# A change to a kernel

A Trainium2 kernel in raw Bass. Each change is traced through the code before it is run; then its result is given, and at the end why.

## The inputs

From the reference program:

~~~python
kernel_name = 'mk_macaron_d4_jaxref_r8_8a83c4'
~~~

The reference program's inputs, by name, type and shape:

~~~text
L0_attn_x: float32 [8, 512, 128]
L0_attn_Wqkv: float32 [384, 128]
L0_attn_bqkv: float32 [384]
L0_attn_Wr: float32 [257, 8]
L0_attn_br: float32 [257]
L0_ffn_gate_w: float32 [8, 128]
L0_ffn_experts_gate_up: float32 [8, 352, 128]
L0_ffn_experts_down: float32 [8, 128, 176]
L0_ffn_shared_gate_w: float32 [352, 128]
L0_ffn_shared_up_w: float32 [352, 128]
L0_ffn_shared_down_w: float32 [128, 352]
L0_ffn_shared_expert_gate_w: float32 [1, 128]
L1_attn_Wq: float32 [128, 128]
L1_attn_Wk: float32 [128, 128]
L1_attn_Wv: float32 [128, 1024]
L1_attn_Wo: float32 [1024, 128]
L1_ffn_in_proj_w: float32 [384, 128]
L1_ffn_in_proj_b: float32 [384]
L1_ffn_out_w: float32 [128, 128]
L1_ffn_out_b: float32 [128]
L1_ffn_ln1_g: float32 [128]
L1_ffn_ln1_b: float32 [128]
L1_ffn_router_w: float32 [8, 128]
L1_ffn_router_b: float32 [8]
L1_ffn_w1: float32 [8, 128, 128]
L1_ffn_b1: float32 [8, 128]
L1_ffn_w2: float32 [8, 128, 128]
L1_ffn_b2: float32 [8, 128]
L1_ffn_ln2_g: float32 [128]
L1_ffn_ln2_b: float32 [128]
L2_attn_Wq: float32 [128, 128]
L2_attn_Wv: float32 [128, 128]
L2_attn_Wc: float32 [128, 128]
L2_attn_Wp1: float32 [128, 128]
L2_attn_Wp2: float32 [128, 128]
L2_attn_identity: float32 [128]
L2_ffn_router_w: float32 [8, 128]
L2_ffn_expert_fc: float32 [8, 128, 512]
L2_ffn_expert_proj: float32 [8, 128, 512]
L3_attn_Wq: float32 [16, 8, 128]
L3_attn_bq: float32 [16, 8]
L3_attn_Wk: float32 [16, 8, 128]
L3_attn_bk: float32 [16, 8]
L3_attn_Wv: float32 [16, 8, 128]
L3_attn_bv: float32 [16, 8]
L3_attn_Wo: float32 [128, 128]
L3_attn_bo: float32 [128]
L3_ffn_router_w: float32 [64, 128]
L3_ffn_w_gate: float32 [64, 128, 96]
L3_ffn_w_up: float32 [64, 128, 96]
L3_ffn_w_down: float32 [64, 96, 128]
L3_ffn_ws_gate_up: float32 [128, 192]
L3_ffn_ws_down: float32 [96, 128]
~~~

## The kernel

This version passes the check below. Parts that the changes do not touch are left out, as marked.

~~~python
import numpy as np
import concourse.bass as bass
from concourse import mybir
from contextlib import ExitStack
F32 = mybir.dt.float32
BF16 = mybir.dt.bfloat16
U32 = mybir.dt.uint32
I32 = mybir.dt.int32
ALU = mybir.AluOpType
ACT = mybir.ActivationFunctionType
AX = mybir.AxisListType
NB, T, D = 8, 512, 128
N = NB * T
TILES = T // 128
HEADS, HD = 16, 8
BIG = 1e30
class PoolDmaCount:
    def __init__(self, sem, base):
        self.sem, self.base = sem, base
    def wait(self, eng, n):
        eng.wait_ge(self.sem, self.base + n)
# ... lines 22 to 30 left out
    def sb(self, name, shape, dt=F32):
        return self.ctx.enter_context(self.nc.sbuf_tensor(f"{self.name}_{name}", shape, dt))
    def ps(self, name, shape=(128, 512), dt=F32):
        return self.ctx.enter_context(self.nc.psum_tensor(f"{self.name}_{name}", list(shape), dt))
    def sem(self, name):
        s = self.ctx.enter_context(self.nc.semaphore(f"{self.name}_{name}"))
        self.sems.append(s)
        return s
# ... lines 39 to 74 left out
def bc(ap, n):
    return ap.unsqueeze(2).to_broadcast([ap.shape[0], ap.shape[1], n])
def prep(nc, name, W, src, xnt, xn=None, permuted=False, affine=None, route=None, eps=1e-5):
    with Stage(nc, name) as st:
# ... lines 79 to 86 left out
        ident = st.sb("ident", [128, 128])
# ... lines 88 to 91 left out
        kind = route and route["kind"]
        if route:
            E, R, G = route["experts"], route["rows"], route["parts"]
            wr = st.sb("wr", [128, R])
# ... lines 96 to 98 left out
            psL = st.ps("psL")
            psG = [st.ps(f"psG{i}") for i in range(4)]
            lg = st.sb("lg", [128, AT, R])
            mx = st.sb("mx", [128, AT])
            ex = st.sb("ex", [128, AT, E])
            sm = st.sb("sm", [128, AT])
            ri = st.sb("ri", [128, AT])
# ... lines 106 to 118 left out
        const_in = st.sem("const_in")
# ... lines 120 to 132 left out
        shifted = st.sem("shifted")
        exps_done = st.sem("exps_done")
# ... lines 135 to 139 left out
        with nc.Block() as block:
# ... lines 141 to 174 left out
            def _(v):
# ... lines 176 to 179 left out
                def link(ins, done=0):
                    STEPS[0] += 1
                    ins.then_inc(dve, 1)
                    v.wait_ge(dve, done + STEPS[0])
                    v.sem_inc(paced, 1)
# ... lines 185 to 219 left out
                L = psL[:, 0:AT * R].rearrange("p (k e) -> p k e", k=AT)
# ... lines 221 to 319 left out
def moe(nc, name, W, kind, X, xnt, table, hn=None, permuted=False):
# ... lines 321 to 325 left out
    with Stage(nc, name) as st:
# ... lines 327 to 330 left out
        xT = st.sb("xT", [128, 2, T])
# ... lines 332 to 357 left out
        const_in = st.sem("const_in")
# ... lines 359 to 363 left out
        up_done = st.sem("up_done")
# ... lines 365 to 378 left out
        with nc.Block() as block:
# ... lines 380 to 418 left out
            def _(pe):
# ... lines 420 to 432 left out
                def up(b, s, c):
                    m = rows[c]
                    pe.wait_ge(mid_done, b * C + c + 1)
                    if kind == "L2":
                        if c % 4 == 0:
                            pe.wait_ge(masked, b * 8 + c // 4 + 3)
                        pe.matmul(psG[c % 2][:], w1[:, c * 128:(c + 1) * 128], xm[:, c // 4 % 2],
                                  start=True, stop=True).then_inc(up_done, 1)
                        return
                    pe.matmul(psG[c % 2][0:m], w1[:, c * 128:c * 128 + m], xT[:, s], start=True, stop=True)
                    if kind == "L0":
                        pe.matmul(psU[c % 2][0:m], wu[:, c * 128:c * 128 + m], xT[:, s], start=True, stop=True)
                    rep(b, s, c, m).then_inc(up_done, 1)
# ... lines 446 to 520 left out
                    def link(ins):
                        STEPS[0] += 1
                        ins.then_inc(dve, 1)
                        v.wait_ge(dve, i * PER + STEPS[0])
                        v.sem_inc(paced, 1)
# ... lines 526 to 587 left out
def attention(nc, name, W, kind, xnt, S, X, out):
# ... lines 589 to 594 left out
    added = kind in ("rel", "causal")
# ... lines 596 to 606 left out
    with Stage(nc, name) as st:
        ident = st.sb("ident", [128, 128])
# ... lines 609 to 613 left out
        xT = st.sb("xT", [128, 2, T])
# ... lines 615 to 645 left out
        ri = st.sb("ri", [128, 2, HEADS])
# ... lines 647 to 654 left out
        if kind in ("causal", "block"):
# ... lines 656 to 672 left out
        const_in = st.sem("const_in")
# ... lines 674 to 709 left out
            def link(ins):
                STEPS[0] += 1
                ins.then_inc(step, 1)
                eng.wait_ge(step, STEPS[1] + STEPS[0])
                eng.sem_inc(paced, 1)
# ... lines 715 to 732 left out
        with nc.Block() as block:
# ... lines 734 to 817 left out
            def _(pe):
# ... lines 819 to 847 left out
                def pair(i, last):
                    for s in range(2):
# ... lines 850 to 867 left out
                        def scores(u):
# ... lines 869 to 885 left out
                            if split:
                                L = width(it)
# ... lines 888 to 984 left out
            def _(a):
# ... lines 986 to 1010 left out
                def pair(i, last):
                    for s in range(2):
# ... lines 1013 to 1017 left out
                        for u in range(U):
# ... lines 1019 to 1028 left out
                            else:
                                L = width(it)
# ... lines 1031 to 1042 left out
            def _(v):
# ... lines 1044 to 1082 left out
                def pair(i, last):
                    STEPS = [0]
                    def link(ins):
                        STEPS[0] += 1
                        ins.then_inc(dve, 1)
                        v.wait_ge(dve, i * PER + STEPS[0])
                    for s in range(2):
# ... lines 1090 to 1094 left out
                        def lowest(u):
                            it, h = divmod(u, PERT)
                            L = width(it)
# ... lines 1098 to 1186 left out
def heads_attention(nc, name, W, key, xnt, X, SPREAD):
# ... lines 1188 to 1196 left out
        kind = TASK.get(i)
        if kind in ("q", "k", "v"):
# ... lines 1199 to 1202 left out
        if kind in ("t", "o", "y"):
# ... lines 1204 to 1211 left out
    both = NS - LEAD
# ... lines 1213 to 1218 left out
    with Stage(nc, name) as st:
        ident = st.sb("ident", [128, 128])
# ... lines 1221 to 1231 left out
        xT = st.sb("xT", [128, 2, T])
# ... lines 1233 to 1241 left out
        mx = st.sb("mx", [128, 2, TILES, 4])
# ... lines 1243 to 1247 left out
        ri = st.sb("ri", [128, 2, HEADS])
# ... lines 1249 to 1253 left out
        const_in = st.sem("const_in")
        filled = st.sem("filled")
# ... lines 1256 to 1281 left out
        with nc.Block() as block:
            @block.sync
            def _(sp):
# ... lines 1285 to 1305 left out
                def lay(name, s, slot):
                    return SPREAD[name][s].rearrange("(g r c) (m t) -> r g (c m) t", g=4, c=HD, m=4)[slot]
# ... lines 1308 to 1356 left out
                def link(ins):
                    steps[0] += 1
                    ins.then_inc(pool_step, 1)
                    pool.wait_ge(pool_step, steps[0])
# ... lines 1361 to 1550 left out
                def link(ins):
                    steps[0] += 1
                    ins.then_inc(dve_step, 1)
                    v.wait_ge(dve_step, steps[0])
# ... lines 1555 to 1606 left out
def positions(nc, name, W, X, S):
    UNITS, K = 8, 4
# ... lines 1609 to 1611 left out
    LOTS, AT = 2, 16
# ... lines 1613 to 1620 left out
        for kind, u in (("o", w - 2), ("y", w + TURN), ("h", w - 3), ("l", w - 3)):
            if live(u):
                used[kind, u] = len(used)
    with Stage(nc, name) as st:
        ident = st.sb("ident", [128, 128])
# ... lines 1626 to 1635 left out
        wr = st.sb("wr", [128, 8])
# ... lines 1637 to 1642 left out
        shift = st.sb("shift", [128, UNITS, K])
# ... lines 1644 to 1654 left out
        mx = st.sb("mx", [128, 2, K, HEADS])
        sh = st.sb("sh", [128, 2, K, 8, HEADS])
        e = st.sb("e", [128, 2, K, 8, HEADS])
        sm = st.sb("sm", [128, 2, K, HEADS])
        ri = st.sb("ri", [128, 2, K, HEADS])
# ... lines 1660 to 1664 left out
        lg = st.sb("lg", [128, UNITS * K, 8])
        lm = st.sb("lm", [128, UNITS * K])
        ex = st.sb("ex", [128, UNITS * K, 8])
# ... lines 1668 to 1679 left out
        const_in = st.sem("const_in")
# ... lines 1681 to 1696 left out
        shifted = st.sem("shifted")
# ... lines 1698 to 1707 left out
        h_done = st.sem("h_done")
# ... lines 1709 to 1754 left out
                def link(ins):
                    steps[0] += 1
                    ins.then_inc(pool_step, 1)
                    pool.wait_ge(pool_step, steps[0])
# ... lines 1759 to 1960 left out
                def link(ins):
                    steps[0] += 1
                    ins.then_inc(dve_step, 1)
                    v.wait_ge(dve_step, steps[0])
# ... lines 1965 to 2073 left out
        ident = st.sb("ident", [128, 128])
# ... lines 2075 to 2088 left out
        const_in = st.sem("const_in")
# ... lines 2090 to 2178 left out
def scan_attention(nc, name, W, xnt, X, PT):
    LEVELS = 9
    size = [513] + [256 >> k for k in range(LEVELS)]
    with Stage(nc, name) as st:
# ... lines 2183 to 2189 left out
        xT = st.sb("xT", [128, 2, T])
# ... lines 2191 to 2205 left out
        def add(left, right, out, m, need):
            nb = min(NB, max(1, T // m))
            for b0 in range(0, NB, nb):
                combines.append((left[:, b0:b0 + nb], right[:, b0:b0 + nb], out[:, b0:b0 + nb], nb, m, need))
# ... lines 2210 to 2225 left out
        const_in = st.sem("const_in")
# ... lines 2227 to 2239 left out
        combined = st.sem("combined")
# ... lines 2241 to 2247 left out
        with nc.Block() as block:
# ... lines 2249 to 2278 left out
            def _(pe):
# ... lines 2280 to 2302 left out
                for n, (left, right, _, nb, m, need) in enumerate(combines):
# ... lines 2304 to 2307 left out
                    if ahead:
                        pe.wait_ge(combined, ahead)
# ... lines 2310 to 2327 left out
            def _(a):
                a.wait_ge(eps_set, 1)
                with a.Fori(0, NB) as b:
                    a.wait_ge(q_ready, b + 1)
                    a.copy(seq[:, bass.ds(b, 1), 1:513], psP[0][:].unsqueeze(1)).then_inc(q_copied, 1)
# ... lines 2333 to 2343 left out
            def _(v):
# ... lines 2345 to 2350 left out
                for n, (_, _, out, nb, m, _) in enumerate(combines):
                    c = nb * m
                    if n == DOWN:
                        v.wait_ge(combined, DOWN)
# ... lines 2355 to 2358 left out
                    if n >= 2:
                        v.wait_ge(combined, n - 1)
                    v.reciprocal(rinv[:, n % 2, 0:c], root[:, n % 2, 0:c]).then_inc(inverted, 1)
                    v.wait_ge(inverted, n + 1)
                    v.tensor_tensor(out, psZ[n % 2][:, 0:c].rearrange("p (b m) -> p b m", b=nb),
                                    rinv[:, n % 2, 0:c].rearrange("p (b m) -> p b m", b=nb), ALU.mult).then_inc(combined, 1)
                v.wait_ge(combined, CN)
                with v.Fori(0, NB // 2) as i:
                    for s in range(2):
# ... lines 2368 to 2372 left out
                        stored[s].wait(v, i * 64)
# ... lines 2374 to 2377 left out
EX, FX, CAP = 64, 96, 64
ROWX = D + EX
def capacity_moe(nc, name, W, X, full, XW, SLOT):
    AT = N // 128
    GROUPS, GT = 4, 8
# ... lines 2383 to 2388 stand in the diff
        wsg = st.sb("wsg", [128, 2 * FX])
        wsd = st.sb("wsd", [FX, D])
        ramp = st.sb("ramp", [128, HALF])
        slot_no = st.sb("slot_no", [EX, CAP])
# ... lines 2393 to 2395 left out
        xT = st.sb("xT", [128, NB, T])
# ... lines 2397 to 2401 left out
        mx = st.sb("mx", [128, 2, TILES])
        lg = st.sb("lg", [128, 2, TILES, EX])
        ex = st.sb("ex", [128, 2, TILES, EX])
        v8 = st.sb("v8", [128, 2, TILES, 8])
        left = st.sb("left", [128, 2, TILES, 128])
        sm = st.sb("sm", [128, 2, TILES])
        ri = st.sb("ri", [128, 2, TILES])
        order = [st.sb(f"order{j}", [128, HALF]) for j in range(2)]
        top = st.sb("top", [128, CAP])
        both = [st.sb(f"both{j}", [EX, 2 * CAP]) for j in range(2)]
# ... lines 2412 to 2415 left out
        hs = st.sb("hs", [FX, 2, T])
        idxf = st.sb("idxf", [128, PAIRS])
        idxi = st.sb("idxi", [128, PAIRS], I32)
        twice = st.sb("twice", [128, PAIRS])
        away = st.sb("away", [128, PAIRS])
        adds = st.sb("adds", [128, PAIRS], I32)
        same = st.sb("same", [128, PAIRS, 128])
        xg = st.sb("xg", [128, 4, ROWX])
        xgT = st.sb("xgT", [128, 2, 128])
        wgu = st.sb("wgu", [128, 4, 2, 2, FX])
        wd = st.sb("wd", [FX, 4, 2, D])
        wv = st.sb("wv", [128, 4])
# ... lines 2428 to 2434 stand in the diff
        psG = st.ps("psG")
        psU = st.ps("psU")
        psO = st.ps("psO")
        psZ = st.ps("psZ")
        psH, psY, psC = [psG, psU], [psO, psM], [psZ, psL]
        const_in = st.sem("const_in")
# ... lines 2441 to 2450 left out
        shifted = st.sem("shifted")
        exps_done = st.sem("exps_done")
# ... lines 2453 to 2469 left out
        rows_in = [st.sem(f"rows_in{c}") for c in range(PAIRS // CHUNK)]
# ... lines 2471 to 2473 left out
        gathered = [st.pool_dma_sem(16 * len(range(s, PAIRS, 3))) for s in range(3)]
        added = st.pool_dma_sem(16 * PAIRS)
# ... lines 2476 to 2478 left out
        up_done = st.sem("up_done")
        silu_done = st.sem("silu_done")
        h_done = st.sem("h_done")
        down_done = st.sem("down_done")
        y_done = st.sem("y_done")
        combined = st.sem("combined")
        z_done = st.sem("z_done")
# ... lines 2486 to 2488 left out
        with nc.Block() as block:
            @block.sync
            def _(sp):
# ... lines 2492 to 2494 left out
                sp.dma_start(wr[:], W["L3_router"]).then_inc(const_in, 16)
# ... lines 2496 to 2499 left out
                sp.dma_start(slot_no[:], W["iota8"][0:EX, 0:CAP]).then_inc(later_in, 16)
# ... lines 2501 to 2527 left out
            def _(pool):
# ... lines 2529 to 2534 left out
                def gather(q):
# ... lines 2536 to 2539 left out
                    pool.indirect_dma_start(out=xg[:, q % 4], out_offset=None, in_=XW,
                                            in_offset=bass.IndirectOffsetOnAxis(ap=idxi[:, q:q + 1], axis=0)
                                            ).then_inc(gathered[q % 3].sem, 16)
                def add(q):
# ... lines 2544 to 2550 stand in the diff
                for q in range(3):
# ... lines 2552 to 2561 stand in the diff
                pe.wait_ge(const_in, 16 * NCN)
                def turn(b):
                    pe.wait_ge(normed, b // 2 + 1)
# ... lines 2565 to 2568 left out
                    ins.then_inc(turned, 1)
                def logits(b):
                    pe.wait_ge(turned_taken, b + 1)
# ... lines 2572 to 2579 stand in the diff
                    if b >= 1:
                        pe.wait_ge(order_kept, b)
                    wide = EX if b < NB // 2 else 2 * EX
                    for k in range(TILES):
                        ins = pe.transpose(psM[0:wide, k * 128:(k + 1) * 128], left[:, b % 2, k, 0:wide], ident[:])
                    ins.then_inc(left_turned, 1)
                def shared(b):
                    if b >= 1:
                        pe.wait_ge(shared_mult, b)
                    pe.matmul(psG[0:FX], wsg[:, 0:FX], xT[:, b], start=True, stop=True)
                    pe.matmul(psU[0:FX], wsg[:, FX:2 * FX], xT[:, b], start=True, stop=True).then_inc(shared_ready, 1)
                def shared_down(b):
                    pe.wait_ge(shared_mult, b + 1)
                    if b >= 1:
                        pe.wait_ge(residual, b)
                    for k in range(TILES):
# ... lines 2596 to 2608 stand in the diff
                    if b + 1 < NB:
                        shared(b + 1)
                    shared_down(b)
                pe.wait_ge(halves_done, 1)
                pe.matmul(psZ[0:EX, 0:CAP], ident[:, EX:2 * EX], top[:], start=True, stop=True).then_inc(second_moved, 1)
                pe.wait_ge(listed, 1)
                pe.transpose(psZ[:, 0:EX], tok[:].rearrange("e a c -> e (a c)"), ident[0:EX, 0:EX]).then_inc(list_turned, 1)
                pe.wait_ge(idx_done, 1)
                def pair_turn(q):
                    gathered[q % 3].wait(pe, 16 * (q // 3 + 1))
                    if q >= 2:
                        pe.wait_ge(pair_taken, q - 1)
                    pe.transpose(psX[q % 2][:, 0:128], xg[:, q % 4, 0:D], ident[:]).then_inc(pair_turned, 1)
                def up(q):
                    pe.wait_ge(pair_taken, q + 1)
                    pe.wait_ge(w_in[q % 4], 32 * (q // 4 + 1))
                    if q >= 2:
                        pe.wait_ge(h_done, q - 1)
                    for w in range(2):
                        for a in range(2):
                            at = w * 128 + a * CAP
                            ins = pe.matmul(psH[q % 2][0:FX, at:at + CAP], wgu[:, q % 4, a, w], xgT[:, q % 2, a * CAP:(a + 1) * CAP],
                                            start=True, stop=True)
                    ins.then_inc(up_done, 1)
                def down(q):
                    pe.wait_ge(h_done, q + 1)
# ... lines 2635 to 2640 left out
                def combine(q):
                    pe.wait_ge(same_done, q // CHUNK + 1)
                    pe.wait_ge(y_done, q + 1)
                    if q >= 2:
# ... lines 2645 to 2658 stand in the diff
                    if b < NB:
                        a.wait_ge(turned, b + 1)
                        a.copy(xT[:, b], psX[b % 2][:]).then_inc(turned_taken, 1)
                    if b >= 1:
                        a.wait_ge(shifted, b)
                        if b >= 3:
                            a.wait_ge(chosen, b - 2)
                        a.activation(ex[:, (b - 1) % 2], lg[:, (b - 1) % 2], ACT.Exp).then_inc(exps_done, 1)
                for b in range(NB):
                    a.wait_ge(shared_ready, b + 1)
                    if b >= 2:
# ... lines 2670 to 2690 stand in the diff
                def link(ins):
                    steps[0] += 1
                    ins.then_inc(dve, 1)
                    v.wait_ge(dve, steps[0])
# ... lines 2695 to 2705 left out
                def norm(g):
                    v.wait_ge(rstd_done, g + 1)
                    for k in range(g * GT, (g + 1) * GT):
                        ins = v.tensor_scalar(rw[:, k, 0:D], x[:, k], mv[:, k, 0:1], rstd[:, k:k + 1],
                                              ALU.subtract, ALU.mult)
                    ins.then_inc(normed, 1)
# ... lines 2712 to 2718 stand in the diff
                    v.tensor_tensor(lg[:, s], L, bc(mx[:, s], EX), ALU.subtract).then_inc(shifted, 1)
                def choose(b):
                    s = b % 2
                    at = 0 if b < NB // 2 else EX
                    v.wait_ge(exps_done, b + 1)
                    for k in range(TILES):
                        ins = v.max(v8[:, s, k], ex[:, s, k])
                    link(ins)
                    if b >= 2:
                        v.wait_ge(left_turned, b - 1)
                    for k in range(TILES):
                        ins = v.match_replace(left[:, s, k, at:at + EX], v8[:, s, k], ex[:, s, k], -1.0)
                    ins.then_inc(left_done, 1)
                    link(v.tensor_reduce(sm[:, s], v8[:, s], AX.X, ALU.add))
                    link(v.reciprocal(ri[:, s], sm[:, s]))
                    v.wait_ge(left_done, b + 1)
                    wt = rw[:, batch(b), D:ROWX]
                    link(v.scalar_tensor_tensor(out=wt, in0=left[:, s, :, at:at + EX], scalar=0.0, in1=ex[:, s],
                                                op0=ALU.is_lt, op1=ALU.mult))
                    v.tensor_tensor(wt, wt, bc(ri[:, s], EX), ALU.mult).then_inc(chosen, 1)
                def keep(b):
                    r = slice(0, EX) if b < NB // 2 else slice(EX, 2 * EX)
                    c = slice(b % (NB // 2) * T, (b % (NB // 2) + 1) * T)
                    v.wait_ge(left_turned, b + 1)
                    v.scalar_tensor_tensor(out=order[0][r, c], in0=psM[r], scalar=0.0, in1=ramp[r, c],
                                           op0=ALU.is_lt, op1=ALU.mult).then_inc(order_kept, 1)
                def shared_h(b):
                    v.wait_ge(shared_silu, b + 1)
                    v.tensor_tensor(hs[:, b % 2], sg[:, b % 2], psU[0:FX], ALU.mult).then_inc(shared_mult, 1)
                def shared_sum(b):
                    v.wait_ge(shared_out, b + 1)
                    v.scalar_tensor_tensor(out=x[:, batch(b)], in0=psO[:].rearrange("p (k d) -> p k d", k=TILES), scalar=0.5,
# ... lines 2751 to 2769 stand in the diff
                    ins = v.max(part, order[c % 2][:])
                    if c == CAP // 8 - 1:
# ... lines 2772 to 2779 left out
                v.tensor_copy(both[0][:, 0:CAP], top[0:EX])
# ... lines 2781 to 2802 left out
                for c in range(PAIRS // CHUNK):
                    q = slice(c * CHUNK, (c + 1) * CHUNK)
                    v.wait_ge(rows_in[c], 16)
                    v.tensor_tensor(same[:, q], same[:, q], bc(idxf[:, q], 128), ALU.is_equal).then_inc(same_done, 1)
                v.wait_ge(same_done, PAIRS // CHUNK)
# ... lines 2808 to 2812 left out
                for q in range(-1, PAIRS + 2):
                    if 0 <= q < PAIRS:
                        gathered[q % 3].wait(v, 16 * (q // 3 + 1))
# ... lines 2816 to 2819 left out
                        v.wait_ge(silu_done, q + 1)
                        if q >= 2:
                            v.wait_ge(down_done, q - 1)
                        v.tensor_tensor(h[:, q % 2], su[:, q % 2], psH[q % 2][0:FX, 128:256], ALU.mult).then_inc(h_done, 1)
                    if 0 <= q - 1 < PAIRS:
                        v.wait_ge(down_done, q)
                        v.wait_ge(picked, q)
                        if q - 1 >= 2:
                            v.wait_ge(combined, q - 2)
# ... lines 2829 to 2831 left out
def relative_attention(nc, name, W, xnt, X, PR, SPREAD):
# ... lines 2833 to 2848 left out
        kind, b = EVEN.get(n % SLOTS), n // SLOTS
# ... lines 2850 to 2865 left out
    with Stage(nc, name) as st:
        ident = st.sb("ident", [128, 128])
# ... lines 2868 to 2884 left out
        xT = st.sb("xT", [128, T])
# ... lines 2886 to 2898 left out
        mx = st.sb("mx", [128, 2, 2, 4])
# ... lines 2900 to 2905 left out
        ri = st.sb("ri", [128, 2, HEADS])
# ... lines 2907 to 2910 left out
        const_in = st.sem("const_in")
# ... lines 2912 to 2950 left out
        def lay(key, s, slot):
            return SPREAD[key][s].rearrange("(g r c) (m t) -> r g (c m) t", g=4, c=HD, m=4)[slot]
# ... lines 2953 to 2955 left out
        with nc.Block() as block:
# ... lines 2957 to 3042 left out
                def link(ins):
                    steps[0] += 1
                    ins.then_inc(pool_step, 1)
                    pool.wait_ge(pool_step, steps[0])
# ... lines 3047 to 3318 left out
            def _(v):
                steps = [0]
                def link(ins):
                    steps[0] += 1
                    ins.then_inc(dve_step, 1)
                    v.wait_ge(dve_step, steps[0])
# ... lines 3325 to 3352 left out
                def highest(n, pair):
# ... lines 3354 to 3361 left out
                    for e in range(2):
                        g = 2 * pair + e
                        v.tensor_tensor_reduce(out=t[:, n % 4, g], in0=psR[ring["S", n, pair] % RING][:, e], in1=pos[:, it, g],
                                               scale=1.0, scalar=-3e38, op0=ALU.add, op1=ALU.max,
                                               accum_out=mx[:, n // 2 % 2, n % 2, g:g + 1]).then_inc(max_done, 1)
# ... lines 3367 to 3407 left out
NCON = {"L0": 4, "L1": 7, "L2": 3}
BLOCKS = N // 128 + 7
SORTED = BLOCKS * 128
SROW = 132
WROW = {"L1": 392, "L2": 1024}
PARTS = (0, 8, 40, 80, 81)
PACK = 113
def sorted_moe(nc, name, W, kind, X, S, full):
# ... lines 3416 to 3422 stand in the diff
        tri = st.sb("tri", [128, 128])
        pack = st.sb("pack", [128, PACK])
# ... lines 3425 to 3447 left out
        xT = st.sb("xT", [128, 2, 128])
        h = st.sb("h", [128, 2, 512])
        ys = st.sb("ys", [128, BLOCKS, D])
        if normed_here:
            x = st.sb("x", [128, AT, D])
            kept = st.sb("kept", [128, 2, 512])
            wr = st.sb("wr", [128, 8])
            yT = st.sb("yT", [128, 2, 512])
            stats = st.sb("stats", [128, AT, 6])
            mv = st.sb("mv", [128, AT, 2])
# ... lines 3458 to 3468 stand in the diff
            eid = st.sb("eid", [128, AT])
            gb = st.sb("gb", [128, 2, D])
            stats = st.sb("stats", [128, BLOCKS, 6])
            mv = st.sb("mv", [128, BLOCKS, 2])
            vare = st.sb("vare", [128, BLOCKS])
            rstd = st.sb("rstd", [128, BLOCKS])
            half = st.sb("half", [128, BLOCKS])
        psX = [st.ps(f"psX{i}") for i in range(2)]
        psH = [st.ps(f"psH{i}") for i in range(2)]
        psO = [st.ps(f"psO{i}") for i in range(2)]
        psL = st.ps("psL")
        psR = st.ps("psR")
        const_in = st.sem("const_in")
        x_in = [st.sem(f"x_in{g}") for g in range(GROUPS)]
        filled = st.sem("filled")
# ... lines 3484 to 3486 left out
        rstd_done = st.sem("rstd_done")
        normed = st.sem("normed")
# ... lines 3489 to 3496 stand in the diff
        which_done = st.sem("which_done")
        scattered = st.pool_dma_sem(16 * (AT + BLOCKS))
# ... lines 3499 to 3501 left out
        xs_in = [st.sem(f"xs_in{n}") for n in range(len(LOTS))]
# ... lines 3503 to 3505 left out
        up_done = st.sem("up_done")
# ... lines 3507 to 3511 left out
        NCN = 4 if normed_here else 6
        R8, STEP, JOTA, PCOL, TID = PARTS
        lot_of = [n for n, (a, z) in enumerate(LOTS) for j in range(a, z)]
        def block_rows(j):
            return S["XS"][j * 128:(j + 1) * 128]
# ... lines 3517 to 3540 stand in the diff
                    sp.dma_start(xs[:, a:z], S["XS"][a * 128:z * 128].rearrange("(j p) c -> p j c", p=128)
                                 ).then_inc(xs_in[n], 16)
            @block.gpsimd
            def _(pool):
# ... lines 3545 to 3549 left out
                def add(j):
                    pool.indirect_dma_start(out=full, out_offset=bass.IndirectOffsetOnAxis(ap=xi[:, j:j + 1], axis=0),
                                            in_=ys[:, j], in_offset=None, compute_op=ALU.add).then_inc(scattered.sem, 16)
# ... lines 3553 to 3558 left out
                pool.wait_ge(filled, 16)
                for g in range(GROUPS):
# ... lines 3561 to 3564 left out
                    for k in range(g * GT, (g + 1) * GT):
                        pool.indirect_dma_start(out=S["XS"], out_offset=bass.IndirectOffsetOnAxis(ap=sloti[:, k:k + 1], axis=0),
                                                in_=rows[:, k], in_offset=None).then_inc(scattered.sem, 16)
# ... lines 3568 to 3580 left out
                if normed_here:
                    pool.wait_ge(y_done, BLOCKS)
                    add(BLOCKS - 1)
                else:
                    pool.wait_ge(y_done, len(LOTS))
                    for j in range(*LOTS[-1]):
                        add(j)
                scattered.wait(pool, 16 * (AT + BLOCKS))
            @block.tensor
            def _(pe):
# ... lines 3591 to 3621 left out
                def up(j):
                    pe.wait_ge(block_taken, j + 1)
                    pe.wait_ge(first_laid, j + 1)
                    if j >= 2:
                        pe.wait_ge(act_done, j - 1)
                    for c in range(4 if kind == "L2" else 1):
                        ins = pe.matmul(psH[j % 2][:, c * 128:(c + 1) * 128], wg[:, j % 4, c * 128:(c + 1) * 128], xT[:, j % 2],
                                        start=True, stop=True)
                    ins.then_inc(up_done, 1)
# ... lines 3631 to 3645 left out
                for j in range(BLOCKS):
                    up(j)
                    if j + 2 < BLOCKS:
# ... lines 3649 to 3651 left out
                down(BLOCKS - 1)
            @block.scalar
            def _(a):
                if normed_here:
                    for q in range(8):
                        a.wait_ge(turned, q + 1)
# ... lines 3658 to 3665 stand in the diff
                        a.wait_ge(up_done, j - 1)
                    a.copy(xT[:, j % 2], psX[j % 2][:, 0:128]).then_inc(block_taken, 1)
                def lay(j):
                    e = a.value_load(which[0:1, j:j + 1], min_val=0, max_val=7)
                    if j >= 4:
                        a.wait_ge(down_done, j - 3)
                    a.copy(wg[:, j % 4, 0:CUT], wall[:, bass.ds(e, 1), 0:CUT].rearrange("p o c -> p (o c)")
                           ).then_inc(first_laid, 1)
                a.wait_ge(which_done, 1)
                a.wait_ge(w_in, 16)
                lay(0)
# ... lines 3677 to 3679 left out
                for j in range(BLOCKS):
                    a.wait_ge(up_done, j + 1)
                    if kind == "L2":
                        if j >= 2:
                            a.wait_ge(squared, j - 1)
                        a.activation(kept[:, j % 2], psH[j % 2][:], ACT.Relu).then_inc(act_done, 1)
# ... lines 3686 to 3699 left out
                if kind == "L2":
                    a.wait_ge(down_done, BLOCKS)
                    a.mul(ys[:, BLOCKS - 1], psO[(BLOCKS - 1) % 2][:, 0:D], 0.5).then_inc(y_done, 1)
            @block.vector
            def _(v):
                steps = [0]
                def link(ins):
                    steps[0] += 1
                    ins.then_inc(dve, 1)
                    v.wait_ge(dve, steps[0])
                if normed_here:
# ... lines 3711 to 3721 left out
                    def norm(g):
                        v.wait_ge(rstd_done, g + 1)
                        for k in range(g * GT, (g + 1) * GT):
                            ins = v.tensor_scalar(rows[:, k, 0:D], x[:, k], mv[:, k, 0:1], rstd[:, k:k + 1],
                                                  ALU.subtract, ALU.mult)
# ... lines 3727 to 3729 left out
                    link(v.tensor_copy(rows[:, :, D:SROW], bc(pack[:, TID:TID + AT], SROW - D)))
# ... lines 3731 to 3733 left out
                        norm(g - 1)
                    norm(GROUPS - 1)
# ... lines 3736 to 3748 stand in the diff
                else:
                    v.wait_ge(const_in, 16 * NCN)
                    v.wait_ge(set_done, 4)
                    link(v.tensor_scalar(gb[:], gb[:], 0.5, None, ALU.mult))
                    v.tensor_tensor(gt[:], pack[:, JOTA:JOTA + 8].unsqueeze(1).to_broadcast([128, AT, 8]), bc(eid[:], 8),
                                    ALU.is_equal).then_inc(chosen, 1)
                    link(v.tensor_copy(rows[:, :, D:SROW], bc(pack[:, TID:TID + AT], SROW - D)))
# ... lines 3756 to 3775 left out
                link(v.tensor_tensor(past[:], cblk[:].unsqueeze(1).to_broadcast([128, BLOCKS, 8]),
                                     bc(pack[:, JOTA:JOTA + BLOCKS], 8), ALU.is_le))
                link(v.tensor_reduce(eb[:], past[:], AX.X, ALU.add))
                v.tensor_scalar(which[:], eb[0:1], 7.0, None, ALU.min).then_inc(which_done, 1)
                def lay(j):
                    if j < BLOCKS:
                        e = v.value_load(which[0:1, j:j + 1], min_val=0, max_val=7)
                        if j >= 4:
                            v.wait_ge(down_done, j - 3)
                        v.tensor_copy(wg[:, j % 4, CUT:WR], wall[:, bass.ds(e, 1), CUT:WR].rearrange("p o c -> p (o c)")
                                      ).then_inc(second_laid, 1)
                v.wait_ge(which_done, 1)
# ... lines 3788 to 3793 stand in the diff
                    if kind == "L2":
                        for j in range(a, z):
                            v.wait_ge(act_done, j + 1)
                            if j >= 2:
                                v.wait_ge(down_done, j - 1)
                            v.tensor_tensor(h[:, j % 2], kept[:, j % 2], kept[:, j % 2], ALU.mult).then_inc(squared, 1)
# ... lines 3800 to 3814 stand in the diff
                            ins = v.tensor_scalar(ys[:, j], ys[:, j], mv[:, j, 0:1], rstd[:, j:j + 1], ALU.subtract, ALU.mult)
                        link(ins)
# ... lines 3817 to 3864 left out
def program(nc, W, out, stages):
    full = nc.dram_tensor("X", [N + SORTED, D], F32).ap()
    X = full[0:N]
    S = {
        "Xfull": full,
        "XW": nc.dram_tensor("XW", [N + CAP, ROWX], F32).ap(),
        "SLOT": nc.dram_tensor("SLOT", [EX, CAP], F32).ap(),
        "PT": nc.dram_tensor("PT", [2, 128, 128], F32).ap(),
        "XNT": nc.dram_tensor("XNT", [D, N], F32).ap(),
        "XN": nc.dram_tensor("XN", [N, D], F32).ap(),
        "H": nc.dram_tensor("H", [N, D], F32).ap(),
        "Y": nc.dram_tensor("Y", [N, D], F32).ap(),
        "PR": nc.dram_tensor("PR", [16, 128 * RW + 128], F32).ap(),
        "SPREAD": {key: [nc.dram_tensor(f"SPREAD_{key}{s}", [128, 4 * (T // 2 if key[0] == "r" else T)], BF16).ap()
                         for s in range(2)] for key in ("q", "lA", "lB", "rA", "rB")},
        "XS": nc.dram_tensor("XS", [SORTED, SROW], F32).ap(),
        "EID": nc.dram_tensor("EID", [128, N // 128], F32).ap(),
        "GT": nc.dram_tensor("GT", [27, N], F32).ap(),
# ... lines 3883 to 3891 left out
def layout(inputs):
    f = np.float32
    I = {k: np.asarray(v) for k, v in inputs.items()}
# ... lines 3895 to 3928 left out
    def pack(tid):
# ... lines 3930 to 3990 left out
    wr, br = I["L0_attn_Wr"], I["L0_attn_br"]
# ... lines 3992 to 4034 left out
    arrays, W = {}, {}
    for name, a in layout(inputs).items():
        arrays[f"in_{name}_dram"] = a
        W[name] = nc.dram_tensor(f"in_{name}_dram", a.shape, mybir.dt.from_np(a.dtype), kind="ExternalInput").ap()
# ... lines 4039 to 4042 left out
~~~

## The check

Each version is built for the chip and then run in the instruction-level simulator with its race detector on. The run must end, and the outputs must be finite and agree with the reference within bounds. A version can fail by a data race, a semaphore race, a deadlock, NaN or inf, wrong values, a read of memory that it has not written, or a refusal by the build. The simulator fills memory that was never written with NaN and refuses most reads of bytes that still belong to an earlier tile.

## Change 1, to the kernel above

~~~diff
--- before.py
+++ after.py
@@ -2383,6 +2383,7 @@
     PAIRS = EX // 2
     HALF = N // 2
     CHUNK = 8
+    ZS = 6
     with Stage(nc, name) as st:
         ident = st.sb("ident", [128, 128])
         wr = st.sb("wr", [128, EX])
@@ -2428,7 +2429,7 @@
         su = st.sb("su", [FX, 2, 128])
         h = st.sb("h", [FX, 2, 128])
         y = st.sb("y", [128, 2, D])
-        z = st.sb("z", [128, 4, D])
+        z = st.sb("z", [128, ZS, D])
         psX = [st.ps(f"psX{i}") for i in range(2)]
         psL = st.ps("psL")
         psM = st.ps("psM")
@@ -2544,7 +2545,7 @@
                     pool.wait_ge(z_done, q + 1)
                     added.wait(pool, 16 * q)
                     pool.indirect_dma_start(out=full, out_offset=bass.IndirectOffsetOnAxis(ap=adds[:, q:q + 1], axis=0),
-                                            in_=z[:, q % 4], in_offset=None, compute_op=ALU.add).then_inc(added.sem, 16)
+                                            in_=z[:, q % ZS], in_offset=None, compute_op=ALU.add).then_inc(added.sem, 16)
                 pool.wait_ge(idx_done, 1)
                 pool.wait_ge(xw_stored, 16 * NB)
                 pool.wait_ge(later_in, 16 * NLATER)
@@ -2552,10 +2553,11 @@
                     gather(q)
                 pool.wait_ge(adds_done, 1)
                 pool.wait_ge(x_stored, 16 * NB)
-                for q in range(PAIRS):
+                for q in range(PAIRS + 2):
                     if q + 3 < PAIRS:
                         gather(q + 3)
-                    add(q)
+                    if q >= 2:
+                        add(q - 2)
                 added.wait(pool, 16 * PAIRS)
             @block.tensor
             def _(pe):
@@ -2572,8 +2574,7 @@
                     if b >= 2:
                         pe.wait_ge(shifted, b - 1)
                     for k in range(TILES):
-                        at = (b % 2 * TILES + k) * EX
-                        ins = pe.matmul(psL[:, at:at + EX], xT[:, b, k * 128:(k + 1) * 128], wr[:], start=True, stop=True)
+                        ins = pe.matmul(psC[b % 2][:, k * EX:(k + 1) * EX], xT[:, b, k * 128:(k + 1) * 128], wr[:], start=True, stop=True)
                     ins.then_inc(logits_ready, 1)
                 def turn_left(b):
                     pe.wait_ge(left_done, b + 1)
@@ -2596,13 +2597,13 @@
                         ins = pe.matmul(psO[:, k * D:(k + 1) * D], hs[:, b % 2, k * 128:(k + 1) * 128], wsd[:], start=True,
                                         stop=True)
                     ins.then_inc(shared_out, 1)
-                for b in range(NB + 2):
+                for b in range(NB + 3):
                     if b < NB:
                         turn(b)
                     if 0 <= b - 1 < NB:
                         logits(b - 1)
-                    if 0 <= b - 2 < NB:
-                        turn_left(b - 2)
+                    if 0 <= b - 3 < NB:
+                        turn_left(b - 3)
                 pe.wait_ge(later_in, 16 * NLATER)
                 shared(0)
                 for b in range(NB):
@@ -2645,14 +2646,14 @@
                         pe.wait_ge(z_done, q - 1)
                     pe.matmul(psC[q % 2][:, 0:D], same[:, q], y[:, q % 2], start=True, stop=True).then_inc(combined, 1)
                 for q in range(-1, PAIRS + 2):
-                    if 0 <= q + 1 < PAIRS:
-                        pair_turn(q + 1)
-                    if 0 <= q < PAIRS:
-                        up(q)
                     if 0 <= q - 2 < PAIRS:
                         combine(q - 2)
                     if 0 <= q - 1 < PAIRS:
                         down(q - 1)
+                    if 0 <= q < PAIRS:
+                        up(q)
+                    if 0 <= q + 1 < PAIRS:
+                        pair_turn(q + 1)
             @block.scalar
             def _(a):
                 for b in range(NB + 1):
@@ -2670,21 +2671,21 @@
                         a.wait_ge(shared_mult, b - 1)
                     a.activation(sg[:, b % 2], psG[0:FX], ACT.Silu).then_inc(shared_silu, 1)
                 for q in range(-1, PAIRS + 2):
+                    if 0 <= q - 2 < PAIRS:
+                        a.wait_ge(combined, q - 1)
+                        if q - 2 >= ZS:
+                            added.wait(a, 16 * (q - 2 - ZS + 1))
+                        a.copy(z[:, (q - 2) % ZS], psC[(q - 2) % 2][:, 0:D]).then_inc(z_done, 1)
+                    if 0 <= q < PAIRS:
+                        a.wait_ge(up_done, q + 1)
+                        if q >= 2:
+                            a.wait_ge(h_done, q - 1)
+                        a.activation(su[:, q % 2], psH[q % 2][0:FX, 0:128], ACT.Silu).then_inc(silu_done, 1)
                     if 0 <= q + 1 < PAIRS:
                         a.wait_ge(pair_turned, q + 2)
                         if q + 1 >= 2:
                             a.wait_ge(up_done, q)
                         a.copy(xgT[:, (q + 1) % 2], psX[(q + 1) % 2][:, 0:128]).then_inc(pair_taken, 1)
-                    if 0 <= q < PAIRS:
-                        a.wait_ge(up_done, q + 1)
-                        if q >= 2:
-                            a.wait_ge(h_done, q - 1)
-                        a.activation(su[:, q % 2], psH[q % 2][0:FX, 0:128], ACT.Silu).then_inc(silu_done, 1)
-                    if 0 <= q - 2 < PAIRS:
-                        a.wait_ge(combined, q - 1)
-                        if q - 2 >= 4:
-                            added.wait(a, 16 * (q - 5))
-                        a.copy(z[:, (q - 2) % 4], psC[(q - 2) % 2][:, 0:D]).then_inc(z_done, 1)
             @block.vector
             def _(v):
                 steps = [0]
@@ -2712,7 +2713,7 @@
                 def shift(b):
                     s = b % 2
                     v.wait_ge(logits_ready, b + 1)
-                    L = psL[:, s * TILES * EX:(s + 1) * TILES * EX].rearrange("p (k e) -> p k e", k=TILES)
+                    L = psC[s][:, 0:TILES * EX].rearrange("p (k e) -> p k e", k=TILES)
                     link(v.tensor_reduce(mx[:, s], L, AX.X, ALU.max))
                     if b >= 2:
                         v.wait_ge(exps_done, b - 1)
@@ -2751,19 +2752,19 @@
                                            in1=x[:, batch(b)], op0=ALU.mult, op1=ALU.add).then_inc(residual, 1)
                 moments(0)
                 moments(1)
-                for b in range(NB + 3):
+                for b in range(NB + 4):
                     if b % 2 == 0 and b < NB:
                         norm(b // 2)
                         if b // 2 + 2 < GROUPS:
                             moments(b // 2 + 2)
-                    if b == 3:
+                    if b == 4:
                         v.wait_ge(later_in, 16 * NLATER)
-                    if 0 <= b - 1 < NB:
-                        shift(b - 1)
                     if 0 <= b - 2 < NB:
-                        choose(b - 2)
+                        shift(b - 2)
                     if 0 <= b - 3 < NB:
-                        keep(b - 3)
+                        choose(b - 3)
+                    if 0 <= b - 4 < NB:
+                        keep(b - 4)
                 v.wait_ge(order_kept, NB)
                 for c in range(CAP // 8):
                     part = top[:, 8 * c:8 * c + 8]
@@ -3416,7 +3417,7 @@
     AT = N // 128
     GROUPS, GT = 4, 8
     normed_here = kind == "L2"
-    LOTS = [(0, 8), (8, 16), (16, 24), (24, 32), (32, BLOCKS)]
+    LOTS = [(0, 8), (8, 16), (16, 24), (24, 32), (32, 36), (36, BLOCKS)]
     WR, CUT = WROW[kind], {"L1": 128, "L2": 512}[kind]
     with Stage(nc, name) as st:
         ident = st.sb("ident", [128, 128])
@@ -3458,11 +3459,7 @@
             vare = st.sb("vare", [128, AT])
             rstd = st.sb("rstd", [128, AT])
             half = st.sb("half", [128, AT])
-            lg = st.sb("lg", [128, AT, 8])
             mx = st.sb("mx", [128, AT])
-            ex = st.sb("ex", [128, AT, 8])
-            sm = st.sb("sm", [128, AT])
-            ri = st.sb("ri", [128, AT])
             pm = st.sb("pm", [128, AT])
             eq = st.sb("eq", [128, AT, 8])
         else:
@@ -3489,8 +3486,6 @@
         turned = st.sem("turned")
         turned_taken = st.sem("turned_taken")
         logits_ready = st.sem("logits_ready")
-        shifted = st.sem("shifted")
-        exps_done = st.sem("exps_done")
         chosen = st.sem("chosen")
         ranked = st.sem("ranked")
         slots_done = st.sem("slots_done")
@@ -3517,24 +3512,23 @@
         with nc.Block() as block:
             @block.sync
             def _(sp):
+                sp.dma_start(pack[:], W[f"{kind}_pack"]).then_inc(const_in, 16)
+                sp.dma_start(tri[:], W["tri"]).then_inc(const_in, 16)
                 if normed_here:
+                    sp.dma_start(wr[:], W["L2_router"]).then_inc(const_in, 16)
+                    sp.dma_start(ident[:], W["ident"]).then_inc(const_in, 16)
                     tiles = X.rearrange("(g k p) c -> g p k c", k=GT, p=128)
                     for g in range(GROUPS):
                         sp.dma_start(x[:, g * GT:(g + 1) * GT], tiles[g]).then_inc(x_in[g], 16)
                 else:
                     sp.dma_start(eid[:], S["EID"]).then_inc(const_in, 16)
-                sp.dma_start(ident[:], W["ident"]).then_inc(const_in, 16)
-                sp.dma_start(tri[:], W["tri"]).then_inc(const_in, 16)
-                sp.dma_start(pack[:], W[f"{kind}_pack"]).then_inc(const_in, 16)
-                sp.dma_start(S["XS"], W["XS_fill"]).then_inc(filled, 16)
-                if normed_here:
-                    sp.dma_start(wr[:], W["L2_router"]).then_inc(const_in, 16)
-                else:
+                    sp.dma_start(ident[:], W["ident"]).then_inc(const_in, 16)
                     sp.dma_start(gb[:, 0], W["L1_ln2_g"].to_broadcast([128, D])).then_inc(const_in, 16)
                     sp.dma_start(gb[:, 1], W["L1_ln2_b"].to_broadcast([128, D])).then_inc(const_in, 16)
                     tiles = S["H"].rearrange("(t g p) c -> g p t c", t=GT, p=128)
                     for g in range(GROUPS):
                         sp.dma_start(rows[:, g * GT:(g + 1) * GT, 0:D], tiles[g]).then_inc(x_in[g], 16)
+                sp.dma_start(S["XS"], W["XS_fill"]).then_inc(filled, 16)
                 sp.dma_start(wall[:], W[f"{kind}_wg"].rearrange("(e p) c -> p e c", p=128)).then_inc(w_in, 16)
                 scattered.wait(sp, 16 * AT)
                 for n, (a, z) in enumerate(LOTS):
@@ -3658,8 +3652,6 @@
                         if q >= 2:
                             a.wait_ge(logits_ready, q - 1)
                         a.copy(yT[:, q % 2], psX[q % 2][:]).then_inc(turned_taken, 1)
-                    a.wait_ge(shifted, 1)
-                    a.activation(ex[:], lg[:], ACT.Exp).then_inc(exps_done, 1)
                 def take(j):
                     a.wait_ge(block_turned, j + 1)
                     if j >= 2:
@@ -3736,13 +3728,7 @@
                     v.wait_ge(logits_ready, 8)
                     L = psL[:, 0:AT * 8].rearrange("p (k e) -> p k e", k=AT)
                     link(v.tensor_reduce(mx[:], L, AX.X, ALU.max))
-                    v.tensor_tensor(lg[:], L, bc(mx[:], 8), ALU.subtract).then_inc(shifted, 1)
-                    v.wait_ge(exps_done, 1)
-                    link(v.tensor_reduce(sm[:], ex[:], AX.X, ALU.add))
-                    link(v.reciprocal(ri[:], sm[:]))
-                    link(v.tensor_tensor(ex[:], ex[:], bc(ri[:], 8), ALU.mult))
-                    link(v.tensor_reduce(pm[:], ex[:], AX.X, ALU.max))
-                    link(v.tensor_tensor(eq[:], ex[:], bc(pm[:], 8), ALU.is_equal))
+                    link(v.tensor_tensor(eq[:], L, bc(mx[:], 8), ALU.is_equal))
                     link(v.tensor_tensor(eq[:], eq[:], pack[:, R8:R8 + 8].unsqueeze(1).to_broadcast([128, AT, 8]), ALU.mult))
                     link(v.tensor_reduce(pm[:], eq[:], AX.X, ALU.max))
                     v.tensor_tensor(gt[:], eq[:], bc(pm[:], 8), ALU.is_equal).then_inc(chosen, 1)
@@ -3788,6 +3774,8 @@
                 v.wait_ge(w_in, 16)
                 lay(0)
                 lay(1)
+                if kind == "L1":
+                    lay(2)
                 for n, (a, z) in enumerate(LOTS):
                     v.wait_ge(xs_in[n], 16)
                     v.tensor_copy(xi[:, a:z], xs[:, a:z, D]).then_inc(xi_done, 1)
@@ -3800,15 +3788,14 @@
                             lay(j + 2)
                     else:
                         for j in range(a, z):
+                            if j >= 1:
+                                lay(j + 2)
                             v.wait_ge(down_done, j + 1)
                             v.tensor_tensor(ys[:, j], psO[j % 2][:, 0:D], xs[:, j, 0:D], ALU.add).then_inc(y_taken, 1)
                             v.wait_ge(y_taken, j + 1)
                             link(v.bn_stats(stats[:, j], ys[:, j]))
                             ins = v.bn_aggr(mv[:, j], stats[:, j])
-                            if j + 1 < z:
-                                lay(j + 2)
                         link(ins)
-                        lay(z + 1)
                         v.tensor_scalar(vare[:, a:z], mv[:, a:z, 1], 1e-5, None, ALU.add).then_inc(var_done, 1)
                         v.wait_ge(rstd_done, n + 1)
                         for j in range(a, z):
~~~

### Trace

1. Hunks in order.
 - capacity_moe: `ZS = 6`; `z` grows from 4 to 6 slots; `add` reads `z[:, q % ZS]`.
 - Pool: loop runs `PAIRS + 2` trips, with `add(q - 2)`.
 - PE: logits go to `psC[b % 2]` (psZ, psL), not halves of psL; `turn_left` lags 3, loop NB+3.
 - PE pair loop: order becomes combine, down, up, pair_turn.
 - ACT pair loop: order becomes z, silu, xgT; the `added` count changes.
 - DVE: `shift` reads `psC[s]`; shift/choose/keep lag 2/3/4; the later_in wait moves to b == 4.
 - sorted_moe: LOTS gets six lots; lg, ex, sm, ri, `shifted`, `exps_done` go; SP loads are reordered; ACT loses the Exp; DVE compares logits directly; L1 `lay` is hoisted.

2. Logits banks. `psC = [psZ, psL]`; four matmuls write columns 0–255, 1 KiB of a 2 KiB bank. Each is a single start=True matmul, so nothing accumulates across columns. Reuse: logits(2) writes psZ after `shifted >= 1`, incremented by shift(0)'s last read; logits(7) waits 6, and shift(5) read psL. The reader's `psC[s][:, 0:TILES * EX]` matches. Batch b+1's writes now hit a different bank from shift(b)'s reads, which agrees with the Trainium skill's PSUM page: accesses by two engines at once must be separated by bank × quadrant.

3. Does a later psZ user overtake shift(6)? The identity matmul into psZ waits `halves_done`, after DVE's `v.wait_ge(order_kept, NB)`; keep(7) needs choose(7), and ACT's exp(6) waited `shifted >= 7`. psL's combine(1) comes later still. Ordered.

4. Lagged loops. Trip 0: PE turn(0), DVE norm(0), ACT copies xT 0. Trip 1: PE turn(1), logits(0). Trip 2: DVE norm(1), shift(0). ACT trip 1: xT 1, then exp(0) on `shifted >= 1`. DVE trip 3: shift(1) needs logits(1) of PE trip 2; choose(0) needs exp(0). PE trip 3: turn(3), logits(2) on shifted 1, turn_left(0) on left_done 1 from DVE trip 3.
 Middle b=6: PE logits(5) needs shifted 4 (DVE trip 5); turn_left(3) needs left_done 4 (choose(3), DVE trip 6) and order_kept 3 (keep(2), trip 6). DVE trip 6: shift(4) needs logits_ready 5 (PE trip 5); choose(3) needs exps_done 4 (ACT trip 4) and left_turned 2 (PE trip 4); keep(2) needs left_turned 3 (PE trip 5). ACT trip 6: exp(5) needs chosen 4 (choose(3)) and shifted 6 (DVE trip 7); DVE trip 7's choose(4) needs only exp(4). No cycle.
 Last: turn_left(7) at PE b=10, keep(7) at DVE b=11, exp(7) at ACT b=8. Counts are complete.

5. Two-slot buffers under the longer lag. lg[s]: shift(b) waits `exps_done >= b - 1`. ex[s]: exp(b-1) waits chosen b-2, covering choose(b-3). left[s]: choose(b) waits left_turned b-1. psM: turn_left(b) waits order_kept b. Each guards by count, not trip. The ramp's first reader is keep(0) at b=4, behind the moved wait.

6. z ring. z(k) with k=q-2 at k=6 waits `16 * (6 - 6 + 1)` = 16, so add(0) is complete; at k=31 it waits 416, add(25), the former owner of slot 31%6=1. `add` waits `z_done, q + 1` and `16 * q`, so one accumulate is in flight and the count is unambiguous, as the accumulating-DMA rule requires. z grows by 1024 bytes per partition; the total cannot be formed from printed lines, and the growth is small.

7. Pool delay. Trip 0: gather(3); trip 2: gather(5), add(0); trip 28: gather(31), add(26); trip 33: add(31). Question: gather(p+3) refills xg[(p-1)%4]; formerly add(p-1), hence z_done p, stood ahead of it, now only add(p-3). The guard must sit in lines 2536–2539, left out. A guard in those lines is plausible; it cannot be read. No printed line shows a failure.

8. Pair loop. q=-1: pair_turn(0), xgT 0. q=0: up(0) on pair_taken 1, pair_turn(1); ACT silu(0), xgT 1. q=1: down(0) on h_done 1, up(1), pair_turn(2) on pair_taken 1; ACT silu(1), then xgT 2 on up_done 1. q=2: combine(0) needs y_done 1; y(0) is at DVE q=1 after h(1), which needs silu(1) and up(1), both in trip 1. down(1) needs h(1).
 Middle q=10: combine(8) needs y_done 9 (DVE trip 9) and z_done 7 (ACT trip 8); down(9) needs h_done 10 (DVE trip 9); up(10) needs pair_taken 11 (ACT trip 9) and h_done 9; pair_turn(11) needs pair_taken 10. ACT z(8) needs combined 9, the first PE act of that trip, and 48 of added (add(2)), at Pool trip 4 after gather(7).
 pair_turn(11) needs gather(11) at Pool trip 8, behind add(5), needing z(5) of ACT trip 7. DVE y(9) at trip 10 needs down_done 10 and combined 8. Everything points backward. Ends: down(31) q=32, combine(31) q=33, z(31) q=33.

9. Buffers there: xgT slot waits up_done q; psX waits pair_taken; psH waits h_done q-1, and h follows silu_done, so ACT and DVE do not meet in that bank. psC waits z_done. `down`'s own psY guard is among omitted lines.

10. SP reorder. L2 const_in: pack, tri, wr, ident = 4 = NCN. L1: pack, tri, eid, ident, gb twice = 6 = NCN. `filled` still gates Pool's scatters, and SP has no wait before them.

11. Router. `tensor_tensor(eq, L, bc(mx), is_equal)` has one PSUM input, like the removed subtract; mx is linked. A max returns an element's own value, so equality hits. Removed waits: ACT on shifted, DVE on exps_done; the Exp output had no other printed reader. The old pm softmax value was overwritten by the R8 tie-break, so no gate weight is lost; exp is monotone apart from rounding ties, so selection is the same. The last psL read is linked before `chosen`.

12. LOTS: BLOCKS = 32+7 = 39, so lots cover 0–39. xs_in, the SP loads and the final y_done use `len(LOTS)` or `LOTS[-1]`; the Pool per-lot lines are partly omitted.
 L1 lay: 0,1,2, then j=1 gives 3, j=37 gives 39, dropped by `if j < BLOCKS`. lay(j+2) waits down_done j-1, already exceeded by trip j-1's wait for j. At a lot's end, lay has reached z+1, as formerly. L2 keeps its own lay(j+2) and no lay(2).

13. Forecast: no fault follows from the printed lines. The riskiest access is the earlier xg refill, whose guard is in omitted lines; among printed ones it is the z write, closed by `added.wait(a, 16 * (q - 2 - ZS + 1))`. A pass is expected.

Verdict before the run: it passes the check (chance of passing: 84 in 100).

### Result

The version passed the check. It also gave the right result on a Trainium2 chip.

## Why change 1 passed

A near version failed with a data race:

~~~text
PsumBankConflict: PSUM bank conflict (core 0): DVE READ(r3_19_psL) and the earlier PE WRITE(r3_19_psL) both use PSUM bank 2, partitions 0-31, and nothing orders them: the earlier instruction is PE instruction #16782 and engine DVE is only synchronized with PE instructions through #16774.
Prior Instruction I-45837 :  PE Matmult out=[dt.float32@r3_19_psL_set+448:[[512, 128], [1, 64]]] in=[dt.float32@r3_19_wr_set:[[64, 128], [1, 64]], dt.float32@r3_19_xT_set+896:[[4096, 128], [1, 128]]] start_tensor_calc=True stop_tensor_calc=True tile_size=(128, 128) tile_position=(0, 0)  update:S[r3_19_logits_ready]++1
[cut]
~~~

From that version to this one:

~~~diff
--- before.py
+++ after.py
@@ -2575,6 +2575,5 @@
                         pe.wait_ge(shifted, b - 1)
                     for k in range(TILES):
-                        at = (b % 2 * TILES + k) * EX
-                        ins = pe.matmul(psL[:, at:at + EX], xT[:, b, k * 128:(k + 1) * 128], wr[:], start=True, stop=True)
+                        ins = pe.matmul(psC[b % 2][:, k * EX:(k + 1) * EX], xT[:, b, k * 128:(k + 1) * 128], wr[:], start=True, stop=True)
                     ins.then_inc(logits_ready, 1)
                 def turn_left(b):
@@ -2715,5 +2714,5 @@
                     s = b % 2
                     v.wait_ge(logits_ready, b + 1)
-                    L = psL[:, s * TILES * EX:(s + 1) * TILES * EX].rearrange("p (k e) -> p k e", k=TILES)
+                    L = psC[s][:, 0:TILES * EX].rearrange("p (k e) -> p k e", k=TILES)
                     link(v.tensor_reduce(mx[:, s], L, AX.X, ALU.max))
                     if b >= 2:
~~~

The easiest place to break is the `shift` lag, moved from one trip to two. Of the shifts, `logits(b)` itself waits only for `shifted >= b - 1`, which covers `shift(b-2)`, so it may run beside `shift(b-1)`. Sending alternate batches to `psC[b % 2]`, read back through `psC[s]`, puts these two in different banks; the same wait covers reuse of one bank.

The near version kept both halves in `psL`. Its message names a PE write at `psL_set+448` with xT offset 896: batch 1, k=3, since (1·4+3)·64 = 448 and 512+384 = 896. DVE was synchronized only through #16774, so its read is in `shift(0)`, which waits just `logits_ready` 1; `shift(1)` waits for the count that this write raises. Disjoint columns do not help: the Trainium skill's PSUM page says two engines on one bank and quadrant at once collide, and the message names both, bank 2 and partitions 0-31.

In the kernel before the change the older lag protected the shared bank. Before `logits(b)` in trip b+1, PE ran `turn_left(b-2)`, whose `left_done` came from `choose(b-2)`, issued after `shift(b-1)` on DVE. For `logits(1)`, `turn(2)` waited `normed` 2, and `norm(1)` followed `shift(0)`. With the new lags `turn_left(b-3)` reaches only `shift(b-2)`, and `norm(1)` precedes `shift(0)`.

The trace in hindsight. Step 2 decided it: adjacent batches hit different banks and `shifted` guards reuse. It did not note that the new lag had removed the ordering the shared bank relied on.

The clearest false statement is in step 4: "choose(4) needs only exp(4)". It also waits `left_turned` 3, from `turn_left(2)` in PE trip 5, so the conclusion of no cycle stands. Step 11's "so selection is the same" does not follow where the old exp and scaling rounded two different logits to one value. Step 12 misdescribes the SP loads, which run over `enumerate(LOTS)`; its conclusion holds.

Step 7 rested on a guess about left-out lines of `gather`, and steps 8 and 12 passed over omitted lines. The result shows no fault in the earlier `xg` refill, the reordered pair loop or the six lots for these runs; which left-out line guards the refill remains unseen. The direct logits comparison gave values within the check.

To carry over. When a software-pipeline lag grows, recheck which indirect waits kept a PE write and a DVE read of one PSUM bank apart; separate columns of that bank are not enough, while alternate banks need only the reader's wait for the write and the reuse wait.
